# A change to a kernel

A Trainium2 kernel in raw Bass. Each change is traced through the code before it is run; then its result is given, and at the end why.

## The inputs

The reference program's inputs, by name, type and shape:

~~~text
x: float32 [32, 64, 128]
ctx_1024: float32 [32, 1601, 128]
mask_BxS2_bf1: bool [32, 1601]
L0_xattn_self_out_w: float32 [128, 128]
L0_xattn_self_out_b: float32 [128]
L0_xattn_cross_in_w: float32 [384, 128]
L0_xattn_cross_in_b: float32 [384]
L0_xattn_cross_out_w: float32 [128, 128]
L0_xattn_cross_out_b: float32 [128]
L0_xattn_ln1_g: float32 [128]
L0_xattn_ln1_b: float32 [128]
L0_xattn_ln2_g: float32 [128]
L0_xattn_ln2_b: float32 [128]
L0_xattn_ln3_g: float32 [128]
L0_xattn_ln3_b: float32 [128]
L0_xattn_ffn_w1: float32 [512, 128]
L0_xattn_ffn_b1: float32 [512]
L0_xattn_ffn_w2: float32 [128, 512]
L0_xattn_ffn_b2: float32 [128]
L0_attn_Wq: float32 [128, 128]
L0_attn_Wk: float32 [128, 128]
L0_attn_Wv: float32 [128, 128]
L0_attn_Wo: float32 [128, 128]
L0_attn_fmq_w: float32 [16, 16]
L0_attn_fmq_b: float32 [16]
L0_attn_fmk_w: float32 [16, 16]
L0_attn_fmk_b: float32 [16]
L0_attn_rms_w: float32 [16]
L0_ffn_Wr: float32 [128, 8]
L0_ffn_br: float32 [8]
L0_ffn_W1: float32 [8, 128, 192]
L0_ffn_b1: float32 [8, 192]
L0_ffn_W2: float32 [8, 192, 128]
L0_ffn_b2: float32 [8, 128]
L1_xattn_Wq: float32 [1024, 128]
L1_xattn_Wkv: float32 [2048, 128]
L1_xattn_Wout: float32 [128, 1024]
L1_xattn_b_out: float32 [128]
L1_attn_wq: float32 [128, 128]
L1_attn_bq: float32 [128]
L1_attn_wk: float32 [128, 128]
L1_attn_bk: float32 [128]
L1_attn_wv: float32 [128, 128]
L1_attn_bv: float32 [128]
L1_attn_wg: float32 [128, 128]
L1_attn_bg: float32 [128]
L1_attn_wo: float32 [128, 128]
L1_attn_bo: float32 [128]
L1_attn_wd: float32 [16, 128]
L1_attn_bd: float32 [16]
L1_attn_gamma: float32 [128]
L1_attn_beta: float32 [128]
L1_ffn_Wr: float32 [128, 8]
L1_ffn_br: float32 [8]
L1_ffn_W1: float32 [8, 128, 512]
L1_ffn_b1: float32 [8, 512]
L1_ffn_W2: float32 [8, 128, 512]
L1_ffn_b2: float32 [8, 512]
L1_ffn_W3: float32 [8, 512, 128]
L1_ffn_b3: float32 [8, 128]
~~~

## The kernel

This version passes the check below. Parts that the changes do not touch are left out, as marked.

~~~python
from contextlib import ExitStack
import numpy as np
import concourse.bass as bass
from concourse import mybir
P = 128
B, L, D = 32, 64, 128
S = 1601
PAIRS = B // 2
G = 4
GROUPS = PAIRS // G
H = 16
HD = D // H
HP = H // 2
LH = 8
LD = D // LH
XD = 64
HR = 32
HV = HD + 1
STEPS = 7
E = 8
# ... lines 21 to 23 left out
U1 = E * F1 // P
FT = F2 // P
TOPU = 5
PAD = 8 - TOPU
# ... lines 28 to 30 left out
LN2 = float(np.log(2.0))
KT = -(-S // P)
KL = S - (KT - 1) * P
F32 = mybir.dt.float32
BF16 = mybir.dt.bfloat16
U8 = mybir.dt.uint8
ALU = mybir.AluOpType
ACT = mybir.ActivationFunctionType
AX = mybir.AxisListType.X
STAGES = 9
def layout(items):
    at, n = {}, 0
    for name, w in items:
        at[name] = (n, w)
        n += w
    return at, n
# ... lines 47 to 58 stand in the diff
           ("den_a", L), ("den_b", L),
           ("causal", L), ("rot", P), ("cos", L), ("sin", L), ("cosq", L), ("sinq", L), ("dist", L), ("head4", 4)]
C_AT, C_N = layout(C_ITEMS)
def constants():
    p = np.arange(P)
    t = {}
    t["ident"] = np.eye(P)
    t["head8"] = (p[:, None] // HD == np.arange(H)[None])
    t["head16"] = (p[:, None] // LD == np.arange(LH)[None])
    t["stack"] = (p[:, None] % L == np.arange(L)[None])
    t["half"] = (p[:, None] // L == np.arange(2)[None])
    same = (p[:, None] // L == p[None] // L)
    t["avg64"] = same / L
    t["avg512"] = same / (L * HD)
    row = p % L
# ... lines 74 to 77 left out
    row = p % HR
# ... lines 79 to 82 left out
    for x in range(4):
        for h in range(4):
            a = HR * x + (HV * h if h < 3 else 0)
# ... lines 86 to 90 left out
    rot = np.zeros((P, P))
    rot[p[1::2], p[0::2]] = -1.0
    rot[p[0::2], p[1::2]] = 1.0
    t["rot"] = rot
# ... lines 95 to 101 left out
    t["dist"] = np.clip(np.arange(L)[None] - (p % L)[:, None], 0, None)
# ... lines 103 to 107 left out
def build(nc, A, out, stages=STAGES):
    ctx = ExitStack()
    with ctx:
        c = Shared()
        c.nc, c.A, c.out = nc, A, out
        c.sem = lambda name: ctx.enter_context(nc.semaphore(name))
        sb = lambda name, shape, dt=F32: ctx.enter_context(nc.sbuf_tensor(name, shape, dt))
        c.ps = ctx.enter_context(nc.psum_tensor("banks", [P, 8, 512], F32))
# ... lines 116 to 120 left out
        c.xT = sb("xT", [P, PAIRS + 1, D])
        c.o = sb("o", [P, PAIRS, D])
        c.fold = sb("fold", [P, H, D])
        c.foldv = sb("foldv", [P, H, D])
        c.one = sb("one", [P, 1])
# ... lines 126 to 128 left out
        c.eps = sb("eps", [P, 1])
        c.power = sb("minus_half", [P, 1])
        c.ARENA = 33000
        c.arena = sb("arena", [P, c.ARENA])
        def W(name, a=0, b=None):
            s, n = W_AT[name]
            return c.w[:, s + a:s + (n if b is None else b)]
        def R(name):
            s, n = R_AT[name]
            return c.r[:, s:s + n]
        def C(name):
            s, n = C_AT[name]
            return c.c[:, s:s + n]
        c.W, c.R, c.C = W, R, C
# ... lines 143 to 160 left out
def run_segment(c, parts, last):
    nc = c.nc
    before = []
    for m in parts:
        m.before, before = before, m.after
    with nc.Block() as block:
# ... lines 167 to 175 left out
        def _(sp):
# ... lines 177 to 183 left out
        def _(pe):
            run("pe", pe)
        @block.vector
        def _(dve):
            run("dve", dve)
        @block.scalar
        def _(act):
            run("act", act)
        @block.gpsimd
        def _(pool):
# ... lines 194 to 196 left out
        self.c, self.at = c, 0
    def f32(self, *shape):
        n = int(np.prod(shape))
        v = self.c.arena[:, self.at:self.at + n]
        self.at += n
        assert self.at <= self.c.ARENA, self.at
        if len(shape) > 1:
            names = "abcdef"[:len(shape)]
            v = v.rearrange(f"p ({' '.join(names)}) -> p {' '.join(names)}", **dict(zip(names[1:], shape[1:])))
        return v
# ... lines 207 to 215 left out
def nth(g, j, per=G):
    return g * per + (j + 1)
def spread(ap, n, axis=2):
    if axis == 2:
        return ap.unsqueeze(2).to_broadcast([P, ap.shape[1], n])
    return ap.unsqueeze(1).to_broadcast([P, n, ap.shape[1]])
def setup(c):
# ... lines 223 to 230 left out
    def pool(eng):
        eng.memset(c.xT[:, PAIRS, :], 0.0).then_inc(constant, 1)
        eng.memset(c.one[:], 1.0).then_inc(constant, 1)
        eng.memset(c.dec[:], -5.0 * LN2).then_inc(constant, 1)
        eng.memset(c.eps[:], EPS).then_inc(constant, 1)
        eng.memset(c.power[:], -0.5).then_inc(constant, 1)
    m.engines = dict(sp=sp, pool=pool)
    m.after = [(c.loaded, 64), (constant, 5)]
# ... lines 239 to 243 left out
def wait_if(eng, sem, value):
    if value > 0:
        eng.wait_ge(sem, value)
class Norm:
    def __init__(self, c, k, name, affine=None):
# ... lines 249 to 251 left out
        self.rstd = k.f32(G, 1)
        self.s_stats, self.s_mv, self.s_rstd = (c.sem(f"{name}_{n}") for n in ("stats", "mean_var", "rstd"))
# ... lines 254 to 258 left out
    def dve(self, eng, g, src, dst, wait=None):
# ... lines 260 to 289 left out
        self.var, self.rstd = k.f32(PAIRS), k.f32(PAIRS)
# ... lines 291 to 316 left out
        self.ps, self.ready = c.sem(f"{name}_psum"), c.sem(f"{name}_ready")
# ... lines 318 to 325 left out
class HeadMix:
    def __init__(self, c, k, name):
        self.c = c
        self.spread = k.f32(G, 2, H * L)
        self.pt = k.f32(G, 2 * 512)
# ... lines 331 to 351 left out
    def dve_values(self, eng, g):
        c = self.c
        for j in range(G):
            eng.wait_ge(self.s_vps, nth(g, j))
            half = c.C("half").unsqueeze(1).unsqueeze(3).to_broadcast([P, 2 * HP, 2, HD])
# ... lines 357 to 396 left out
def heads(ap, h=H):
    return ap.rearrange("p (h d) -> p h d", h=h)
def self_attention(c):
    m = Stage()
    k = Carver(c)
    xn, xT = k.f32(G, D), k.f32(G, D)
    sc = k.f32(G, H, L + PAD)
# ... lines 404 to 407 left out
    on, oT, t = k.f32(G, D), k.f32(G, D), k.f32(G, D)
# ... lines 409 to 441 left out
                eng.tensor_reduce(den[:, j, :], heads(pr[:, j, :]), AX, ALU.add).then_inc(s["sums"], 1)
# ... lines 443 to 500 left out
    m.after = [(turny.ready, PAIRS), (s["y_kept"], PAIRS)]
    return m
def cross_attention_0(c):
    m = Stage()
    scale = HD ** -0.5
# ... lines 506 to 516 left out
    mxp, mx = k.f32(2, 2, 2, 4), k.f32(4)
# ... lines 518 to 521 left out
    two = lambda n: [sem(f"{n}{i}") for i in range(2)]
# ... lines 523 to 536 left out
    flat = lambda a: a.rearrange("p s q -> p (s q)")
# ... lines 538 to 544 left out
    def sp(eng):
# ... lines 546 to 550 left out
        def spread_keys(i, b, sh):
            if sh == 0:
                eng.wait_ge(k_split, i * 8 + 4 * b + 4)
            wait_if(eng, st_ps, i * 28 + 14 * b + 7 * sh - 21)
            eng.wait_ge(k4_preset[b], 1)
            for s in (2 * sh, 2 * sh + 1):
                for t, src in ((0, kh), (1, kl), (2, kh)):
                    for rt in range(2):
                        to, at = L * rt + 2 * HD * t, L * rt + 2 * HD * s
                        eng.dma_start(k4[to:to + 2 * HD, b, s, 0:S], src[at:at + 2 * HD, 0:S])\
                           .then_inc(k4_loaded[b][sh], 16)
# ... lines 562 to 609 left out
    def pe(eng):
# ... lines 611 to 615 left out
        def keys(i, b, n):
# ... lines 617 to 621 left out
        def values(i, b, n):
            take_bank7((v_made, i * 8 + 4 * b + n + 1))
            for kt in range(4 * n, min(4 * n + 4, KT)):
                w = P if kt < KT - 1 else KL
                mm = eng.matmul(c.ps[0:w, 7, (kt % 4) * P:(kt % 4 + 1) * P], ctxT[:, b, kt * P:kt * P + w],
                                c.W("c_wv"), start=True, stop=True)
            mm.then_inc(v_ps, 1)
# ... lines 629 to 668 left out
        def scores(i, v, st):
            b, sh = v // 2, v % 2
            at = 7 * v + st
            if st == 0:
                eng.wait_ge(q4b_made, unit_no(i, v) + 1)
            wait_if(eng, p_made, i * 28 + at - 1)
            bank = 2 + 2 * (at % 2)
            for t2 in range(2 if st < STEPS - 1 else 1):
                kt = 2 * st + t2
                w = P if kt < KT - 1 else KL
                for s2 in range(2):
                    for rt in range(2):
                        h = slice(rt * L, rt * L + L)
                        mm = eng.matmul(c.ps[0:w, bank + rt, t2 * 256 + s2 * P:t2 * 256 + (s2 + 1) * P],
                                        k4[h, b, 2 * sh + s2, kt * P:kt * P + w], q4b[h, v % 2, s2, :],
                                        start=True, stop=True)
            mm.then_inc(st_ps, 1)
# ... lines 686 to 801 left out
        eng.tensor_copy(unit, c.C("ident")).then_inc(unit_made, 1)
# ... lines 803 to 837 left out
    def act(eng):
        def keys(i, b, n):
# ... lines 840 to 843 left out
        def values(i, b, n):
            eng.wait_ge(v_ps, i * 8 + 4 * b + n + 1)
            eng.wait_ge(v_preset, 1)
            kts = min(4, KT - 4 * n)
            w = P if n < 3 else KL
            o = v9[0:w, b, 4 * n * H * HV:(4 * n + kts) * H * HV].rearrange("p (h e) -> p h e", e=HV)[:, :, 0:HD]
            s = c.ps[0:w, 7, 0:kts * P].rearrange("p (h e) -> p h e", e=HD)
            eng.activation(o, s, ACT.Copy).then_inc(v_made, 1)
        def exps(i, v, st):
            at = 7 * v + st
            eng.wait_ge(st_ps, i * 28 + at + 1)
            bank = 2 + 2 * (at % 2)
# ... lines 856 to 878 left out
    m.after = [(f_out, PAIRS * UNITS)]
# ... lines 880 to 882 left out
def feed_forward(c):
# ... lines 884 to 910 left out
    def act(eng):
        for g in range(GROUPS):
            wait_if(eng, s["x_ready"], g * G)
            for j in range(G):
                eng.activation(oT[:, j, :], c.o[:, g * G + j, :], ACT.Identity,
                               bias=c.W("c_bv")).then_inc(s["o_copied"], 1)
# ... lines 917 to 943 left out
    m.after = [(s["x_ready"], PAIRS)]
    return m
def linear_attention(c):
# ... lines 947 to 949 left out
    xn, xT = k.f32(G, D), k.f32(G, D)
    qf, kf, v = k.f32(G, 2, P), k.f32(G, 2, P), k.f32(G, D)
    qs = k.f32(G, 2, 2, LH * L)
    at = k.f32(G, LH * L)
    sq, on, oT = k.f32(G, D), k.f32(G, D), k.f32(G, D)
# ... lines 955 to 993 left out
    def act(eng):
# ... lines 995 to 1000 left out
        for g in range(GROUPS):
            pre.act(eng, g)
            turn.act(eng, g, A_, rows(xT))
            for j in range(G):
                eng.wait_ge(s["proj"], nth(g, j))
                for dst, at_, b in ((qf, 0, "l_bq"), (kf, P, "l_bk")):
                    src = c.ps[:, 2 * j + 1, at_:at_ + P]
                    eng.activation(dst[:, j, 0, :], src, ACT.Exp, bias=c.W(b)).then_inc(s["features"], 1)
                    eng.activation(dst[:, j, 1, :], src, ACT.Exp, scale=-1.0,
                                   bias=nb[:, 0:1] if b == "l_bq" else nb[:, 1:2]).then_inc(s["features"], 1)
# ... lines 1011 to 1038 left out
                eng.tensor_reduce(ss[:, j, :], heads(sq[:, j, :], LH), AX, ALU.add).then_inc(s["sums"], 1)
# ... lines 1040 to 1051 left out
    m.after = [(s["x_ready"], PAIRS)]
    return m
def mixture(c, layer):
# ... lines 1055 to 1057 left out
    N = PAIRS
    if layer == 1:
        w1, w2, w3 = k.f32(E * F1), None, k.f32(2 * E * D)
        units, bias, router, row = U1, "m1_b1", "r1", "br1"
        need = lambda e: [(3 * e // 2, 2 * e), (3 * e // 2 + 1, 2 * e + 1)]
    else:
        w1, w2, w3 = k.f32(E * F2), k.f32(E * F2), k.f32(E * FT * D)
        units, bias, router, row = E * FT, "m2_b1", "r2", "br2"
        need = lambda e: [(e * FT + f, e * FT + f) for f in range(FT)]
    bo = k.f32(G * D)
    xn = k.f32(N, D)
    stats, mv, var, rstd = k.f32(N, 6), k.f32(N, 2), k.f32(N), k.f32(N)
# ... lines 1070 to 1075 left out
    gate = k.f32(2, G * P) if layer == 2 else None
# ... lines 1077 to 1082 left out
    xT = lambda g: c.xT[:, g * G:(g + 1) * G, :].rearrange("p i d -> p (i d)")
# ... lines 1084 to 1143 left out
    def act(eng):
# ... lines 1145 to 1152 left out
        for n in range(GROUPS * units):
# ... lines 1154 to 1160 left out
            else:
                wait_if(eng, s["hidden"], n - 1)
                eng.activation(gate[:, n % 2, :], c.ps[:, 2 * (n % 2), :], ACT.Silu,
                               bias=c.W(bias, u, u + 1)).then_inc(s["gate"], 1)
    def pool(eng):
        eng.wait_ge(s["mean_var"], N)
        eng.tensor_tensor(var, mv[:, :, 1], c.eps[:].to_broadcast([P, N]), ALU.add).then_inc(s["var"], 1)
        eng.wait_ge(s["var"], 1)
        eng.tensor_tensor(rstd, var, c.power[:].to_broadcast([P, N]), ALU.pow).then_inc(s["rstd"], 1)
# ... lines 1170 to 1186 left out
            eng.tensor_copy(pr[:, :, 0:E], lg).then_inc(s["probs"], 1)
        eng.tensor_reduce(sm, lg, AX, ALU.max).then_inc(s["max"], 1)
        eng.wait_ge(s["max"], 1)
        eng.tensor_tensor(lg, lg, spread(sm, E), ALU.subtract).then_inc(s["shifted"], 1)
        eng.wait_ge(s["exps"], 1)
        if layer == 1:
            eng.tensor_reduce(rs, ex, AX, ALU.add).then_inc(s["sums"], 1)
# ... lines 1194 to 1196 left out
            eng.tensor_tensor(pr[:, :, 0:E], ex, spread(sm, E), ALU.mult).then_inc(s["probs"], 1)
# ... lines 1198 to 1216 left out
            eng.tensor_reduce(rs, ex, AX, ALU.add).then_inc(s["sums"], 1)
# ... lines 1218 to 1256 left out
    m.after = [(s["out_added"], GROUPS * E), (s["bias_added"], GROUPS)]
# ... lines 1258 to 1260 left out
def queries_1(c):
# ... lines 1262 to 1264 left out
    xn = k.f32(G, D)
# ... lines 1266 to 1269 left out
    def pe(eng):
        eng.wait_ge(s["w_loaded"], 16)
        for a in range(2):
            if a == 1:
                eng.wait_ge(s["folded"], 4)
            for q in range(4):
                for h2 in range(2):
                    r = slice(h2 * XD, (h2 + 1) * XD)
                    for x in range(2):
                        hp = 2 * q + x
# ... lines 1280 to 1299 left out
    m.after = [(turn.ready, PAIRS), (s["folded"], 8)]
    return m
def cross_attention_1(c):
    m = Stage()
    scale = XD ** -0.5
    T = HP
# ... lines 1306 to 1312 left out
    pt = k.f32(2, KT, 2 * P)
    mx, nmx = k.f32(4, 2), k.f32(4, 1)
# ... lines 1315 to 1323 left out
    two = lambda n: [sem(f"{n}{i}") for i in range(2)]
# ... lines 1325 to 1328 left out
    shift, exps = sem("shift_ready"), sem("probs_ready")
    t_ps, t_act, t_dve = sem("turned_psum"), sem("turned_by_act"), sem("turned_by_dve")
    mixed, u_made = sem("mixed_pair"), sem("mix_copied")
    bias_ready, y_ps, recips, y_added = sem("bias_ready"), sem("y_psum"), sem("recips"), sem("y_added")
# ... lines 1333 to 1350 left out
    def pool(eng):
        one = lambda n: c.one[:].to_broadcast([P, n])
        for bt in range(B):
# ... lines 1354 to 1361 left out
            eng.tensor_scalar(hide[:, b, :], mrow8[:, b, 0:S], -1.0, -GONE, ALU.add, ALU.mult).then_inc(hidden, 1)
            eng.wait_ge(q_made, bt // 2 * 4 + 4)
            eng.tensor_tensor(qh[:, b, :], qf[:, b, :], one(H * L), ALU.mult).then_inc(q_high, 1)
            eng.wait_ge(q_high, bt + 1)
            eng.tensor_tensor(ql[:, b, :], qf[:, b, :], qh[:, b, :], ALU.subtract).then_inc(q_split, 1)
    def pe(eng):
# ... lines 1368 to 1372 left out
        def scores(g, half):
            b, hp = g // T % 2, g % T
            if hp == 0 and half == 0:
                eng.wait_ge(ctx_split, g // T + 1)
                eng.wait_ge(q_split, g // T + 1)
            wait_if(eng, taken[half], g)
            q = slice(hp * P, (hp + 1) * P)
            for n in (2 * half, 2 * half + 1):
                a, z = chunks[n]
                o = c.ps[:, n, 0:z - a]
                eng.matmul(o, qh[:, b, q], ch[:, b, a:z], start=True, stop=False)
                eng.matmul(o, qh[:, b, q], cl[:, b, a:z], start=False, stop=False)
                mm = eng.matmul(o, ql[:, b, q], ch[:, b, a:z], start=False, stop=True)
            mm.then_inc(scored[half], 1)
        def turn(g, gr):
            if gr == 0:
                eng.wait_ge(exps, g + 1)
# ... lines 1390 to 1398 left out
        def mix(p, half):
# ... lines 1400 to 1411 left out
            if half == 1:
                mm.then_inc(mixed, 1)
# ... lines 1414 to 1436 left out
        for g in range(TILES + LATE):
            bt, hp = g // T, g % T
# ... lines 1439 to 1457 left out
    def take(eng, copy, g, gr):
        eng.wait_ge(t_ps, 4 * g + gr + 1)
        p = g // 2
        wait_if(eng, mixed, p - 1)
        at = g % 2 * P
# ... lines 1463 to 1465 left out
        else:
            o, s = pt[0:KL, p % 2, KT - 1, at:at + P], c.ps[0:KL, 5, 0:P]
        return copy(o, s)
    def dve(eng):
        def maxima(g, half):
            a, z = halves[half]
            eng.wait_ge(scored[half], g + 1)
            if half == 0:
# ... lines 1474 to 1476 left out
            src = c.ps[:, 2 * half:2 * half + 2, :].rearrange("p x n -> p (x n)")[:, 0:z - a]
            settle(c, eng)
            eng.tensor_tensor_reduce(out=sm[:, g % 4, a:z], in0=src, in1=hide[:, g // T % 2, a:z], scale=1.0,
                                     scalar=-BIG, op0=ALU.add, op1=ALU.max,
                                     accum_out=mx[:, g % 4, half:half + 1]).then_inc(taken[half], 1)
            if half == 1:
                eng.wait_ge(taken[0], g + 1)
                eng.wait_ge(taken[1], g + 1)
                eng.tensor_scalar(nmx[:, g % 4, :], mx[:, g % 4, 0:1], mx[:, g % 4, 1:2], -scale, ALU.max,
                                  ALU.mult).then_inc(shift, 1)
# ... lines 1487 to 1491 left out
        def project(t):
            bt, hp = t // T, t % T
            b = bt % 2
            r = rden[:, b, hp:hp + 1]
            eng.wait_ge(exps, t + 1)
            eng.reciprocal(r, den[:, b, hp:hp + 1]).then_inc(recips, 1)
            eng.wait_ge(recips, t + 1)
            eng.wait_ge(y_ps, t // 2 + 1)
            if hp == 0:
# ... lines 1501 to 1506 left out
            eng.scalar_tensor_tensor(out=acc[:, b, :], in0=c.ps[:, 6, t % 2 * P:t % 2 * P + D], scalar=r, in1=before, op0=ALU.mult,
                                     op1=ALU.add).then_inc(y_added, 1)
        def final(bt):
# ... lines 1510 to 1512 left out
            eng.tensor_tensor(x, c.ps[b * L:(b + 1) * L, 6, 0:D], x, ALU.add).then_inc(out_made, 1)
        eng.tensor_scalar(first_acc, c.R("x_b"), c.C("half")[:, 0:1], None, ALU.mult).then_inc(bias_ready, 1)
# ... lines 1515 to 1518 left out
        for g in range(TILES + LATE):
            bt, hp = g // T, g % T
            if g + 1 < TILES:
                maxima(g + 1, 0)
            if hp in QUERY_SLOTS and bt % 2 == 1 and bt + 1 < B:
                queries(bt // 2 + 1, QUERY_SLOTS[hp])
            if hp == OUT_SLOT and 1 <= bt < B:
# ... lines 1526 to 1535 left out
    def act(eng):
        def exp(g):
            b, hp = g // T % 2, g % T
            eng.wait_ge(shift, g + 1)
            if hp == 0:
                wait_if(eng, recips, g - T)
            eng.activation(sm[:, g % 4, :], sm[:, g % 4, :], ACT.Exp, bias=nmx[:, g % 4, :], scale=scale,
                           accum_out=den[:, b, hp:hp + 1]).then_inc(exps, 1)
        def copy_mix(p):
            eng.wait_ge(mixed, p + 1)
            eng.activation(u[:, p % 2, :], c.ps[:, 7, 0:2 * P], ACT.Copy).then_inc(u_made, 1)
        exp(0)
        for g in range(TILES + 2):
            if g < TILES:
                take(eng, lambda o, s: eng.activation(o, s, ACT.Copy), g, 0).then_inc(t_act, 1)
                take(eng, lambda o, s: eng.activation(o, s, ACT.Copy), g, 1).then_inc(t_act, 1)
            if g + 1 < TILES:
                exp(g + 1)
            if g >= 3 and g % 2 == 1:
                copy_mix(g // 2 - 1)
    m.engines = dict(sp=sp, pool=pool, pe=pe, dve=dve, act=act)
    m.after = [(out_made, B)]
    return m
def rotary_attention(c):
    m = Stage()
    k = Carver(c)
    N = PAIRS
    xn, qT, gate, on = c.fold, c.foldv, c.y, c.o
    wqr, wkr, br = k.f32(D), k.f32(D), k.f32(2)
# ... lines 1565 to 1571 stand in the diff
    mx, rden = k.f32(2, H), k.f32(2, H)
# ... lines 1573 to 1614 stand in the diff
            wait_if(eng, s["rot_b"], 2 * g)
# ... lines 1616 to 1657 stand in the diff
            mm.then_inc(s["probs_psum"], 1)
# ... lines 1659 to 1673 stand in the diff
            eng.wait_ge(s["sqsum"], g + 1)
            wait_if(eng, s["oT"], g)
            eng.matmul(c.ps[:, 7, 0:G * H], c.C("avg512"), rs[:, 1, :], start=True, stop=True).then_inc(s["var_psum"], 1)
        def turn_heads(g):
            eng.wait_ge(s["gated"], g + 1)
            if g + 1 < GROUPS:
                eng.wait_ge(s["centred"], g + 2)
            else:
                eng.wait_ge(s["x_ready"], g)
            for j in range(G):
                mm = eng.transpose(c.ps[:, 7, j * P:(j + 1) * P], on[:, g * G + j, :], c.C("ident"))
            mm.then_inc(s["oT_psum"], 1)
# ... lines 1686 to 1692 stand in the diff
                                skip_group_check=True)
            mm.then_inc(s["out_psum"], 1)
        scores(0)
        for t in range(LAST):
            if t + 1 < N:
                scores(t + 1)
            if 1 <= t <= N:
                mix(t - 1)
            if t < N:
                turn(t)
            for g in range(GROUPS):
                if t == 4 * g + 6:
                    mean(g)
                if t == 4 * g + 8:
                    variance(g)
                if t == 4 * g + 11:
                    turn_heads(g)
                if t == 4 * g + 13:
                    project(g)
    def act(eng):
        eng.wait_ge(s["rot_psum"], 1)
        eng.activation(wqr, c.ps[:, 0, 0:D], ACT.Copy).then_inc(s["rot"], 1)
        eng.activation(wkr, c.ps[:, 0, D:2 * D], ACT.Copy).then_inc(s["rot"], 1)
        eng.activation(br, c.ps[:, 0, 2 * D:2 * D + 2], ACT.Copy).then_inc(s["rot"], 1)
        def spread_keys(g):
            eng.wait_ge(s["rotated"], g + 1)
            for h in range(4):
# ... lines 1720 to 1757 stand in the diff
        def copy(i):
            eng.wait_ge(s["probs_psum"], i + 1)
            wait_if(eng, s["mixed"], i - 1)
            eng.activation(pt[:, i % 2, :].rearrange("p (x n) -> p x n", x=2), c.ps[:, 4:6, :], ACT.Copy)\
               .then_inc(s["probs"], 1)
        for t in range(LAST + 1):
            if 1 <= t <= N:
                copy(t - 1)
# ... lines 1766 to 1773 stand in the diff
                    eng.activation(oT, c.ps[:, 7, :], ACT.Copy).then_inc(s["oT"], 1)
            if t < N:
                exps(t)
    def pool(eng):
        eng.memset(vals.rearrange("p i b h e d -> p (i b h e d)"), 0.0).then_inc(s["preset"], 1)
        eng.wait_ge(s["preset"], 1)
        for h2 in range(2):
            r = slice(h2 * L, (h2 + 1) * L)
            eng.memset(vals[r, :, :, :, h2, HD:HV].rearrange("p i b h d -> p (i b h) d"), 1.0).then_inc(s["preset"], 1)
        eng.wait_ge(s["preset"], 3)
        norms.pool(eng)
        def distances(i):
            eng.wait_ge(s["decay"], 1)
            wait_if(eng, s["scores"], i - 1)
# ... lines 1788 to 1803 stand in the diff
            norms.dve_apply(eng, g, lambda i: c.x[:, i, :], lambda i: xn[:, i, :])
        table = lambda n: spread(c.C(n), 2 * G, 1)
# ... lines 1806 to 1811 stand in the diff
            for n, f in ((0, "q"), (1, "")):
                eng.scalar_tensor_tensor(out=cols(tb[:, n, :]), in0=cols(c.ps[:, 2 * n + 1, :]), scalar=br[:, n:n + 1],
                                         in1=table("sin" + f), op0=ALU.add, op1=ALU.mult).then_inc(s["rot_b"], 1)
            eng.wait_ge(s["rot_a"], 2 * g + 2)
            eng.wait_ge(s["rot_b"], 2 * g + 2)
# ... lines 1817 to 1838 stand in the diff
            eng.reciprocal(rden[:, i % 2, :], view[:, :, HD]).then_inc(s["recips"], 1)
            eng.wait_ge(s["recips"], i + 1)
            eng.tensor_tensor(heads(on[:, i, :]), view[:, :, 0:HD], spread(rden[:, i % 2, :], HD), ALU.mult)\
               .then_inc(s["heads"], 1)
# ... lines 1843 to 1848 stand in the diff
            o = by_head(grp(on, g))
            eng.tensor_tensor(o, o, spread(c.ps[:, 7, 0:G * H], HD), ALU.subtract).then_inc(s["centred"], 1)
            eng.wait_ge(s["centred"], g + 1)
            eng.tensor_tensor(sq, grp(on, g), grp(on, g), ALU.mult).then_inc(s["squares"], 1)
            eng.wait_ge(s["squares"], g + 1)
            wait_if(eng, s["var_psum"], g)
            eng.tensor_reduce(rs[:, 1, :], by_head(sq), AX, ALU.add).then_inc(s["sqsum"], 1)
        def scale(g):
            o = grp(on, g)
            o3 = o.rearrange("p (i d) -> p i d", d=D)
            eng.wait_ge(s["rstd"], g + 1)
            eng.tensor_tensor(by_head(o), by_head(o), spread(rstd, HD), ALU.mult).then_inc(s["normed"], 1)
            eng.wait_ge(s["normed"], g + 1)
            eng.tensor_tensor(o3, o3, four(c.R("a_g")), ALU.mult).then_inc(s["g1"], 1)
# ... lines 1863 to 1868 stand in the diff
            eng.tensor_tensor(grp(c.x, g), c.ps[:, 7, :], grp(c.x, g), ALU.add).then_inc(s["x_ready"], 1)
        for t in range(LAST + 1):
            if 2 <= t < N + 2:
                divide(t - 2)
# ... lines 1873 to 1878 stand in the diff
                    centre(g)
                if t == 4 * g + 9:
                    scale(g)
                if t == 4 * g + 14:
                    add(g)
    m.engines = dict(pe=pe, dve=dve, act=act, pool=pool)
    m.after = [(s["x_ready"], GROUPS)]
    return m
def mixture_1(c):
    return mixture(c, 2)
_INS = ["x", "ctxT", "ctx", "mask", "weights", "rows", "consts", "m1w1", "m1w2", "m1bo", "m2w1", "m2w2", "m2w3", "m2bo", "xw"]
def kernel(**inputs):
    import numpy as _np
    import concourse.bacc as _bacc
    from concourse import mybir as _mybir
# ... lines 1894 to 1901 left out
    def per_item(a):
        z = _np.zeros((GROUPS, G, E, G, D), f)
# ... lines 1904 to 1906 left out
    def halves(a):
        z = _np.zeros((E, 2 * P, D), f)
        for e in range(E):
            at = e * F1 % P
            z[e, at:at + F1] = a[e]
        return rows_of(z.reshape(E * 2 * P, D))
# ... lines 1913 to 1930 left out
    w = dict(self_out=v["L0_xattn_self_out_w"].T, c_wq=wq, c_wk=ciw[D + kq].T, c_wv=ciw[2 * D:].T,
# ... lines 1932 to 1937 left out
             a_wq=v["L1_attn_wq"], a_wqT=v["L1_attn_wq"].T, a_wk=v["L1_attn_wk"], a_wkT=v["L1_attn_wk"].T,
             a_wv=v["L1_attn_wv"].T, a_wg=v["L1_attn_wg"].T, a_wo=v["L1_attn_wo"].T, a_wd=v["L1_attn_wd"].T,
# ... lines 1940 to 1942 left out
    r = dict(self_out_b="L0_xattn_self_out_b", c_out_b="L0_xattn_cross_out_b", ln1_g="L0_xattn_ln1_g",
             ln1_b="L0_xattn_ln1_b", ln2_g="L0_xattn_ln2_g", ln2_b="L0_xattn_ln2_b", ln3_g="L0_xattn_ln3_g",
             ln3_b="L0_xattn_ln3_b", ffn_b2="L0_xattn_ffn_b2", rms="L0_attn_rms_w", x_b="L1_xattn_b_out",
             a_bv="L1_attn_bv", a_bg="L1_attn_bg", a_bo="L1_attn_bo", a_g="L1_attn_gamma", a_b="L1_attn_beta",
             br1="L0_ffn_br", br2="L1_ffn_br", a_bd="L1_attn_bd")
    row = lambda a, n: _np.tile(a, n // a.shape[0])
    ctx = v["ctx_1024"]
    a = dict(
        x=v["x"], ctx=ctx, ctxT=_np.ascontiguousarray(ctx.transpose(0, 2, 1)),
        mask=v["mask_BxS2_bf1"].view(_np.uint8),
# ... lines 1953 to 1955 left out
        m1w1=v["L0_ffn_W1"].transpose(1, 0, 2).reshape(P, E * F1), m1w2=halves(v["L0_ffn_W2"]),
        m1bo=per_item(v["L0_ffn_b2"]), m2bo=per_item(v["L1_ffn_b3"]),
        m2w1=v["L1_ffn_W1"].transpose(1, 0, 2).reshape(P, E * F2), m2w2=v["L1_ffn_W2"].transpose(1, 0, 2).reshape(P, E * F2),
        m2w3=rows_of(v["L1_ffn_W3"].reshape(E * F2, D)),
        xw=_np.concatenate([rows_of(t) for t in (v["L1_xattn_Wq"], v["L1_xattn_Wkv"][:H * XD], v["L1_xattn_Wkv"][H * XD:],
# ... lines 1961 to 1972 left out
~~~

## The check

Each version is built for the chip and then run in the instruction-level simulator with its race detector on. The run must end, and the outputs must be finite and agree with the reference within bounds. A version can fail by a data race, a semaphore race, a deadlock, NaN or inf, wrong values, a read of memory that it has not written, or a refusal by the build. The simulator fills memory that was never written with NaN and refuses most reads of bytes that still belong to an earlier tile. The race detector takes semaphore waits and drains, with what follows from them, as order. Queue order serves between TensorE's matmuls and transposes, except in the row-tile case below; on another engine it does not order a compute instruction's write after an earlier compute instruction's read, whatever the distance. It also counts as data races, when nothing orders them, two engines on one PSUM bank and 32-partition quadrant, reads included; two matmuls from different row tiles of one tiling mode into one bank and quadrant; and two Pool instructions in which different Q7 cores both read or both write the same 16 partitions, the cores being counted from each operand's start partition. A wait on an engine's compute instruction covers its earlier compute instructions. Most reads of SBUF or PSUM bytes last written under another tensor's name are refused, padding included.

## Change 1, to the kernel above

~~~diff
--- before.py
+++ after.py
@@ -47,12 +47,12 @@
 W_ITEMS = [("self_out", D), ("c_wq", 4 * P), ("c_wk", P), ("c_wv", D), ("c_out", D), ("ffn1", F0), ("ffn2", F0),
            ("l_wq", D), ("l_wk", D), ("l_wv", D), ("l_wo", D), ("l_fq", D), ("l_fk", D),
            ("r1", E), ("r2", E), ("m1_b1", U1), ("m2_b1", E * FT), ("m2_b2", E * FT),
-           ("a_wq", D), ("a_wqT", D), ("a_wk", D), ("a_wkT", D), ("a_wv", D), ("a_wg", D), ("a_wo", D), ("a_wd", H),
+           ("a_wq", D), ("a_wqT", D), ("a_wk", D), ("a_wkT", D), ("a_wv", D), ("a_wg", D), ("a_wd", H), ("a_wo", D),
            ("c_bq", 4), ("c_bk", 1), ("c_bv", 1), ("ffn_b1", F0 // P), ("l_bq", 1), ("l_bk", 1), ("a_bq", 1), ("a_bk", 1)]
 W_AT, W_N = layout(W_ITEMS)
 R_ITEMS = [("self_out_b", D), ("c_out_b", D), ("ln1_g", D), ("ln1_b", D), ("ln2_g", D), ("ln2_b", D),
            ("ln3_g", D), ("ln3_b", D), ("ffn_b2", D), ("rms", D), ("x_b", D), ("a_bv", D), ("a_bg", D),
-           ("a_bo", D), ("a_g", D), ("a_b", D), ("br1", E), ("br2", E), ("a_bd", H)]
+           ("a_bd", H), ("a_bo", D), ("a_g", D), ("a_b", D), ("br1", E), ("br2", E)]
 R_AT, R_N = layout(R_ITEMS)
 C_ITEMS = [("ident", P), ("head8", H), ("head16", LH), ("stack", L), ("half", 2), ("avg64", P), ("avg512", P),
            ("low", 1), ("ones", 1), ("own", 2), ("shift", 2 * HD), ("diag", 4 * L), ("num_a", L), ("num_b", L),
@@ -1565,7 +1565,8 @@
     norms = Norms(c, k, "ra_pre")
     kT, ta, tb = k.f32(2, G * D), k.f32(2, G * D), k.f32(2, G * D)
     keys = k.f32(N, 2, 4, L)
-    xm, ge = k.f32(2, G * D), k.f32(2, G * D)
+    dz = k.f32(2, G * H)
+    ge = c.fold
     vals = k.f32(N, 2, HP, 2, HV)
     dk = k.f32(N, H)
     dd, sc, pt = k.f32(2, H * L), k.f32(2, H * L), k.f32(2, 2 * 512)
@@ -1573,42 +1574,60 @@
     rs, vr, rstd = k.f32(2, G * H), k.f32(G * H), k.f32(G * H)
     sq, oT = k.f32(G * D), k.f32(G * D)
     s = {n: c.sem(f"ra_{n}") for n in (
-        "rot_psum", "rot", "preset", "turned", "xT", "mean_psum", "mean", "proj", "rot_a", "rot_b", "rotated", "keys",
-        "gate_psum", "gate_e", "gate_e1", "gate_r", "gate", "decay_psum", "decay_e", "decay_e1", "decay_p", "decay_x",
+        "rot_psum", "rot", "preset", "turned", "xT", "proj", "rot_a", "rot_b", "rotated", "keys",
+        "gate_psum", "gate_z", "gate_e", "gate_e1", "gate_r", "gate", "decay_z", "decay_psum", "decay_e", "decay_e1", "decay_p", "decay_x",
         "decay", "values_psum", "values", "dist", "scores", "max", "shifted", "exps", "probs_psum", "probs", "mixed",
-        "recips", "heads", "rowsum", "mu_psum", "centred", "squares", "sqsum", "var_psum", "var", "rstd", "normed",
+        "recips", "heads", "biased", "rowsum", "mu_psum", "centred", "squares", "sqsum", "var_psum", "logs", "rstd", "normed",
         "g1", "g2", "gated", "oT_psum", "oT", "out_psum", "x_ready")}
     grp = lambda buf, g: buf[:, g * G:(g + 1) * G, :].rearrange("p i d -> p (i d)")
     by_head = lambda a: a.rearrange("p (h d) -> p h d", d=HD)
     four = lambda row: row.unsqueeze(1).to_broadcast([P, G, D])
     LAST = N + 11
+    GW = D + H
+    QUAD = (0, 2, 1, 3)
+    at, _ = R_AT["a_bg"]
+    gate_bias = c.r[:, at:at + GW].unsqueeze(1).to_broadcast([P, 2, GW])
+    gate_ps = c.ps[:, 6:8, 0:2 * GW].rearrange("p x (j n) -> p x j n", j=2)
     def pe(eng):
         for n, (w, b) in enumerate((("a_wq", "a_bq"), ("a_wk", "a_bk"))):
             eng.matmul(c.ps[:, 0, n * D:(n + 1) * D], c.W(w), c.C("rot"), start=True, stop=True)
             mm = eng.matmul(c.ps[:, 0, 2 * D + n:2 * D + n + 1], c.C("rot"), c.W(b), start=True, stop=True)
         mm.then_inc(s["rot_psum"], 1)
-        def values(g, x):
-            bank = 4 + x
-            eng.matmul(c.ps[:, bank, :], c.C("ident"), four(c.R("a_bv")), start=True, stop=False, skip_group_check=True)
-            for j in (2 * x, 2 * x + 1):
+        def gates(g):
+            wait_if(eng, s["gate_e"], g)
+            wait_if(eng, s["gate_z"], g)
+            wait_if(eng, s["decay_z"], g)
+            eng.wait_ge(s["xT"], g + 1)
+            for x in range(2):
+                eng.matmul(c.ps[:, 6 + x, 0:2 * GW], c.C("ident"), gate_bias, start=True, stop=False, skip_group_check=True)
+                for j in range(2):
+                    mm = eng.matmul(c.ps[:, 6 + x, j * GW:(j + 1) * GW], c.xT[:, g * G + 2 * x + j, :],
+                                    c.W("a_wg", 0, GW), start=False, stop=True, skip_group_check=True)
+            mm.then_inc(s["gate_psum"], 1)
+        def decays(g):
+            eng.wait_ge(s["decay_z"], g + 1)
+            eng.matmul(c.ps[:, 5, g * G * H:(g + 1) * G * H], c.C("avg64"), dz[:, g % 2, :], start=True, stop=True)\
+               .then_inc(s["decay_psum"], 1)
+        def values(g):
+            wait_if(eng, s["values"], 4 * g)
+            for j in range(G):
                 for b in range(2):
+                    at = (j % 2) * 2 * D + b * D
                     for h2 in range(2):
-                        at = (j % 2) * 2 * D + b * D
-                        mm = eng.matmul(c.ps[h2 * L:(h2 + 1) * L, bank, at:at + D],
-                                        c.xT[:, g * G + j, b * L:(b + 1) * L], c.W("a_wv"), start=False, stop=True,
-                                        skip_group_check=True)
+                        mm = eng.matmul(c.ps[h2 * L:(h2 + 1) * L, 6 + j // 2, at:at + D],
+                                        c.xT[:, g * G + j, b * L:(b + 1) * L], c.W("a_wv"), start=True, stop=True)
             mm.then_inc(s["values_psum"], 1)
         for g in range(GROUPS):
-            wait_if(eng, s["values"], 4 * g)
+            wait_if(eng, s["xT"], g)
             for j in range(G):
                 i = g * G + j
                 eng.wait_ge(norms.ready, i + 1)
                 mm = eng.transpose(c.ps[:, 4, j * P:(j + 1) * P], xn[:, i, :], c.C("ident"))
             mm.then_inc(s["turned"], 1)
-            for j in range(G):
-                mm = eng.matmul(c.ps[:, 5, j * P:(j + 1) * P], xn[:, g * G + j, :], c.C("avg64"), start=True, stop=True)
-            mm.then_inc(s["mean_psum"], 1)
-            eng.wait_ge(s["xT"], g + 1)
+            gates(g)
+            if g > 0:
+                decays(g - 1)
+        for g in range(GROUPS):
             if g == 0:
                 eng.wait_ge(s["rot"], 3)
             wait_if(eng, s["rot_a"], 2 * g)
@@ -1616,42 +1635,37 @@
             for n, w in enumerate((c.W("a_wqT"), wqr, c.W("a_wkT"), wkr)):
                 mm = eng.matmul(c.ps[:, n, :], w, grp(c.xT, g), start=True, stop=True)
             mm.then_inc(s["proj"], 1)
-            wait_if(eng, s["gate"], g)
-            eng.matmul(c.ps[:, 7, :], c.C("ident"), four(c.R("a_bg")), start=True, stop=False, skip_group_check=True)
-            for j in range(G):
-                mm = eng.matmul(c.ps[:, 7, j * D:(j + 1) * D], c.xT[:, g * G + j, :], c.W("a_wg"), start=False, stop=True,
-                                skip_group_check=True)
-            mm.then_inc(s["gate_psum"], 1)
-            eng.wait_ge(s["mean"], g + 1)
-            for j in range(G):
-                o = c.ps[:, 6, (g * G + j) * H:(g * G + j + 1) * H]
-                eng.matmul(o, c.C("ident"), c.R("a_bd"), start=True, stop=False)
-                mm = eng.matmul(o, xm[:, g % 2, j * P:(j + 1) * P], c.W("a_wd"), start=False, stop=True)
-            mm.then_inc(s["decay_psum"], 1)
-            for x in range(2):
-                values(g, x)
+            if g == 0:
+                decays(GROUPS - 1)
+                eng.wait_ge(s["gate_e"], GROUPS)
+                eng.wait_ge(s["gate_z"], GROUPS)
+            values(g)
         def scores(i):
-            wait_if(eng, s["shifted"], i)
+            wait_if(eng, s["shifted"], i - 1)
             eng.wait_ge(s["dist"], 2 * i + 2)
             eng.wait_ge(s["rotated"], i // G + 1)
             eng.wait_ge(s["keys"], 4 * (i // G) + 4)
             if i == 0:
                 eng.wait_ge(s["rot_b"], 2 * GROUPS)
-            for r in range(4):
-                eng.matmul(c.ps[:, r, 0:4 * L], c.C("ident"), dd[:, i % 2, r * 4 * L:(r + 1) * 4 * L], start=True, stop=False,
-                           skip_group_check=True)
-            for b in range(2):
-                for r in range(4):
-                    h = slice(HR * r, HR * r + HR)
-                    mm = eng.matmul(c.ps[b * L:(b + 1) * L, r, 0:4 * L], qT[h, i, b * L:(b + 1) * L],
-                                    keys[h, i, b].rearrange("p h q -> p (h q)"), start=False, stop=True,
-                                    skip_group_check=True)
+            bank = 2 * (i % 2)
+            for y in range(2):
+                at = slice(y * 4 * L, (y + 1) * 4 * L)
+                for x in range(2):
+                    r = 2 * y + x
+                    eng.matmul(c.ps[:, bank + x, at], c.C("ident"), dd[:, i % 2, r * 4 * L:(r + 1) * 4 * L], start=True,
+                               stop=False, skip_group_check=True)
+                for b in range(2):
+                    for x in range(2):
+                        h = slice(HR * (2 * y + x), HR * (2 * y + x) + HR)
+                        mm = eng.matmul(c.ps[b * L:(b + 1) * L, bank + x, at], qT[h, i, b * L:(b + 1) * L],
+                                        keys[h, i, b].rearrange("p h q -> p (h q)"), start=False, stop=True,
+                                        skip_group_check=True)
             mm.then_inc(s["scores"], 1)
         def turn(i):
             eng.wait_ge(s["exps"], i + 1)
             eng.wait_ge(s["probs"], i)
             if i == 0:
-                eng.wait_ge(s["values"], 4 * GROUPS)
+                eng.wait_ge(s["decay_e"], 1)
             for hp in range(HP):
                 mm = eng.transpose(c.ps[:, 4 + hp // 4, (hp % 4) * P:(hp % 4 + 1) * P], sc[:, i % 2, hp * P:(hp + 1) * P],
                                    c.C("ident"))
@@ -1659,15 +1673,18 @@
         def mix(i):
             eng.wait_ge(s["probs"], i + 1)
             wait_if(eng, s["heads"], i)
-            for hp in range(HP):
+            if i == 0:
+                eng.wait_ge(s["values"], 4 * GROUPS)
+            for n in range(HP):
+                hp = 2 * QUAD[n // 2] + n % 2
                 for b in range(2):
                     mm = eng.matmul(c.ps[b * L:(b + 1) * L, 6, hp * 2 * HV:(hp + 1) * 2 * HV],
-                                    pt[:, i % 2, hp * P + b * L:hp * P + (b + 1) * L],
+                                    pt[:, i % 2, n * P + b * L:n * P + (b + 1) * L],
                                     vals[:, i, b, hp].rearrange("p h d -> p (h d)"), start=True, stop=True)
             mm.then_inc(s["mixed"], 1)
         def mean(g):
             eng.wait_ge(s["rowsum"], g + 1)
-            wait_if(eng, s["var"], g)
+            wait_if(eng, s["logs"], g)
             wait_if(eng, s["x_ready"], g - 1)
             eng.matmul(c.ps[:, 7, 0:G * H], c.C("avg512"), rs[:, 0, :], start=True, stop=True).then_inc(s["mu_psum"], 1)
         def variance(g):
@@ -1686,7 +1703,7 @@
         def project(g):
             eng.wait_ge(s["oT"], g + 1)
             if g + 1 < GROUPS:
-                eng.wait_ge(s["var"], g + 2)
+                eng.wait_ge(s["logs"], g + 2)
             eng.matmul(c.ps[:, 7, :], c.C("ident"), four(c.R("a_bo")), start=True, stop=False, skip_group_check=True)
             for j in range(G):
                 mm = eng.matmul(c.ps[:, 7, j * D:(j + 1) * D], oT[:, j * P:(j + 1) * P], c.W("a_wo"), start=False, stop=True,
@@ -1720,38 +1737,45 @@
                 eng.activation(keys[:, g * G:(g + 1) * G, :, h, :].rearrange("p i b q -> p (i b) q"),
                                kT[:, g % 2, :].rearrange("p (x q) -> p x q", q=L), ACT.Copy,
                                scale=c.C("head4")[:, h:h + 1]).then_inc(s["keys"], 1)
-        for g in range(GROUPS):
-            eng.wait_ge(s["turned"], g + 1)
-            eng.activation(grp(c.xT, g), c.ps[:, 4, :], ACT.Copy).then_inc(s["xT"], 1)
-            eng.wait_ge(s["mean_psum"], g + 1)
-            wait_if(eng, s["decay_psum"], g - 1)
-            eng.activation(xm[:, g % 2, :], c.ps[:, 5, :], ACT.Copy).then_inc(s["mean"], 1)
-            eng.wait_ge(s["gate_psum"], g + 1)
-            wait_if(eng, s["gate_r"], g - 1)
-            eng.activation(ge[:, g % 2, :], c.ps[:, 7, :], ACT.Exp, scale=-1.0).then_inc(s["gate_e"], 1)
-            eng.wait_ge(s["gate_e"], g + 1)
-            eng.activation(ge[:, g % 2, :], ge[:, g % 2, :], ACT.Identity, bias=c.one[:, 0:1]).then_inc(s["gate_e1"], 1)
+        def evict_values(g):
             eng.wait_ge(s["preset"], 3)
+            eng.wait_ge(s["values_psum"], g + 1)
             for x in range(2):
-                eng.wait_ge(s["values_psum"], 2 * g + x + 1)
                 at = g * G + 2 * x
                 for h2 in range(2):
                     r = slice(h2 * L, (h2 + 1) * L)
                     eng.activation(vals[r, at:at + 2, :, :, h2, 0:HD].rearrange("p i b h d -> p (i b h) d"),
-                                   c.ps[r, 4 + x, :].rearrange("p (n e d) -> p n e d", e=2, d=HD)[:, :, h2, :],
+                                   c.ps[r, 6 + x, :].rearrange("p (n e d) -> p n e d", e=2, d=HD)[:, :, h2, :],
                                    ACT.Copy).then_inc(s["values"], 1)
-            if g > 0:
-                spread_keys(g - 1)
+        def add_one(g):
+            eng.wait_ge(s["gate_e"], g + 1)
+            eng.activation(grp(ge, g), grp(ge, g), ACT.Identity, bias=c.one[:, 0:1]).then_inc(s["gate_e1"], 1)
+        two = lambda buf, g: grp(buf, g).rearrange("p (x j d) -> p x j d", x=2, j=2)
+        for g in range(GROUPS):
+            eng.wait_ge(s["turned"], g + 1)
+            eng.activation(grp(c.xT, g), c.ps[:, 4, :], ACT.Copy).then_inc(s["xT"], 1)
+            eng.wait_ge(s["gate_psum"], g + 1)
+            wait_if(eng, s["decay_psum"], g - 1)
+            eng.activation(dz[:, g % 2, :].rearrange("p (x j h) -> p x j h", x=2, j=2), gate_ps[:, :, :, D:GW],
+                           ACT.Copy).then_inc(s["decay_z"], 1)
+            eng.activation(two(ge, g), gate_ps[:, :, :, 0:D], ACT.Exp, scale=-1.0).then_inc(s["gate_e"], 1)
+            eng.activation(two(gate, g), gate_ps[:, :, :, 0:D], ACT.Copy).then_inc(s["gate_z"], 1)
         flat = dk.rearrange("p i h -> p (i h)")
         eng.wait_ge(s["decay_psum"], GROUPS)
-        eng.activation(flat, c.ps[:, 6, 0:N * H], ACT.Exp, scale=-1.0).then_inc(s["decay_e"], 1)
+        eng.activation(flat, c.ps[:, 5, 0:N * H], ACT.Exp, scale=-1.0).then_inc(s["decay_e"], 1)
         eng.wait_ge(s["decay_e"], 1)
         eng.activation(flat, flat, ACT.Identity, bias=c.one[:, 0:1]).then_inc(s["decay_e1"], 1)
-        spread_keys(GROUPS - 1)
+        evict_values(0)
+        spread_keys(0)
         eng.wait_ge(s["decay_p"], 1)
         eng.activation(flat, flat, ACT.Exp, scale=-8.0 * LN2, bias=c.dec[:, 0:1]).then_inc(s["decay_x"], 1)
         eng.wait_ge(s["decay_x"], 1)
         eng.activation(flat, flat, ACT.Ln, scale=-1.0, bias=c.one[:, 0:1]).then_inc(s["decay"], 1)
+        for g in range(1, GROUPS):
+            evict_values(g)
+            spread_keys(g)
+        for g in range(GROUPS):
+            add_one(g)
         def exps(i):
             eng.wait_ge(s["shifted"], i + 1)
             eng.activation(sc[:, i % 2, :], sc[:, i % 2, :], ACT.Exp).then_inc(s["exps"], 1)
@@ -1766,8 +1790,10 @@
             for g in range(GROUPS):
                 if t == 4 * g + 9:
                     eng.wait_ge(s["var_psum"], g + 1)
-                    wait_if(eng, s["rstd"], g)
-                    eng.activation(vr, c.ps[:, 7, 0:G * H], ACT.Identity, bias=c.eps[:, 0:1]).then_inc(s["var"], 1)
+                    wait_if(eng, s["normed"], g)
+                    eng.activation(vr, c.ps[:, 7, 0:G * H], ACT.Ln, bias=c.eps[:, 0:1]).then_inc(s["logs"], 1)
+                    eng.wait_ge(s["logs"], g + 1)
+                    eng.activation(rstd, vr, ACT.Exp, scale=-0.5).then_inc(s["rstd"], 1)
                 if t == 4 * g + 12:
                     eng.wait_ge(s["oT_psum"], g + 1)
                     wait_if(eng, s["out_psum"], g)
@@ -1788,16 +1814,8 @@
             for x in range(2):
                 eng.tensor_tensor(heads(dd[:, i % 2, x * 512:(x + 1) * 512], LH), spread(c.C("dist"), LH, 1),
                                   spread(dk[:, i, x * LH:(x + 1) * LH], L), ALU.mult).then_inc(s["dist"], 1)
-        distances(0)
-        distances(1)
-        for t in range(LAST + 1):
-            for g in range(GROUPS):
-                if t == 4 * g + 9:
-                    eng.wait_ge(s["var"], g + 1)
-                    wait_if(eng, s["normed"], g)
-                    eng.tensor_tensor(rstd, vr, c.power[:].to_broadcast([P, G * H]), ALU.pow).then_inc(s["rstd"], 1)
-            if t + 2 < N:
-                distances(t + 2)
+        for i in range(N):
+            distances(i)
     def dve(eng):
         norms.dve_stats(eng, lambda i: c.x[:, i, :])
         for g in range(GROUPS):
@@ -1806,6 +1824,7 @@
         cols = lambda a: a.rearrange("p (x q) -> p x q", q=L)
         for g in range(GROUPS):
             eng.wait_ge(s["proj"], g + 1)
+            wait_if(eng, s["rotated"], g)
             for n, b, f in ((0, "a_bq", "q"), (1, "a_bk", "")):
                 eng.scalar_tensor_tensor(out=cols(ta[:, n, :]), in0=cols(c.ps[:, 2 * n, :]), scalar=c.W(b),
                                          in1=table("cos" + f), op0=ALU.add, op1=ALU.mult).then_inc(s["rot_a"], 1)
@@ -1817,22 +1836,24 @@
             wait_if(eng, s["keys"], 4 * (g - 1))
             eng.tensor_tensor(grp(qT, g), ta[:, 0, :], tb[:, 0, :], ALU.add)
             eng.tensor_tensor(kT[:, g % 2, :], ta[:, 1, :], tb[:, 1, :], ALU.add).then_inc(s["rotated"], 1)
+            if g == 1:
+                flat = dk.rearrange("p i h -> p (i h)")
+                eng.wait_ge(s["decay_e1"], 1)
+                eng.reciprocal(flat, flat).then_inc(s["decay_p"], 1)
+        def open_gate(g):
             eng.wait_ge(s["gate_e1"], g + 1)
-            eng.reciprocal(ge[:, g % 2, :], ge[:, g % 2, :]).then_inc(s["gate_r"], 1)
+            eng.reciprocal(grp(ge, g), grp(ge, g)).then_inc(s["gate_r"], 1)
             eng.wait_ge(s["gate_r"], g + 1)
-            eng.tensor_tensor(grp(gate, g), c.ps[:, 7, :], ge[:, g % 2, :], ALU.mult).then_inc(s["gate"], 1)
-        flat = dk.rearrange("p i h -> p (i h)")
-        eng.wait_ge(s["decay_e1"], 1)
-        eng.reciprocal(flat, flat).then_inc(s["decay_p"], 1)
+            eng.wait_ge(s["gate_z"], g + 1)
+            eng.tensor_tensor(grp(gate, g), grp(gate, g), grp(ge, g), ALU.mult).then_inc(s["gate"], 1)
         def shift(i):
-            view = c.ps[:, 0:4, 0:4 * L].rearrange("p r (h q) -> p r h q", q=L)
+            bank = 2 * (i % 2)
+            view = c.ps[:, bank:bank + 2, :].rearrange("p x (h q) -> p (x h) q", q=L)
             eng.wait_ge(s["scores"], i + 1)
-            eng.tensor_reduce(mx[:, i % 2, :].rearrange("p (r h) -> p r h", r=4), view, AX, ALU.max).then_inc(s["max"], 1)
+            eng.tensor_reduce(mx[:, i % 2, :], view, AX, ALU.max).then_inc(s["max"], 1)
             eng.wait_ge(s["max"], i + 1)
             wait_if(eng, s["probs_psum"], i - 1)
-            eng.tensor_tensor(sc[:, i % 2, :].rearrange("p (r h q) -> p r h q", r=4, q=L), view,
-                              mx[:, i % 2, :].rearrange("p (r h) -> p r h", r=4).unsqueeze(3).to_broadcast([P, 4, 4, L]),
-                              ALU.subtract).then_inc(s["shifted"], 1)
+            eng.tensor_tensor(heads(sc[:, i % 2, :]), view, spread(mx[:, i % 2, :], L), ALU.subtract).then_inc(s["shifted"], 1)
         def divide(i):
             view = c.ps[:, 6, 0:H * HV].rearrange("p (h e) -> p h e", e=HV)
             eng.wait_ge(s["mixed"], i + 1)
@@ -1843,6 +1864,9 @@
         def sums(g):
             eng.wait_ge(s["heads"], 4 * g + 4)
             wait_if(eng, s["mu_psum"], g)
+            o3 = grp(on, g).rearrange("p (i d) -> p i d", d=D)
+            eng.tensor_tensor(o3, o3, four(c.R("a_bv")), ALU.add).then_inc(s["biased"], 1)
+            eng.wait_ge(s["biased"], g + 1)
             eng.tensor_reduce(rs[:, 0, :], by_head(grp(on, g)), AX, ALU.add).then_inc(s["rowsum"], 1)
         def centre(g):
             eng.wait_ge(s["mu_psum"], g + 1)
@@ -1863,6 +1887,7 @@
             eng.wait_ge(s["g1"], g + 1)
             eng.tensor_tensor(o3, o3, four(c.R("a_b")), ALU.add).then_inc(s["g2"], 1)
             eng.wait_ge(s["g2"], g + 1)
+            eng.wait_ge(s["gate"], g + 1)
             eng.tensor_tensor(o, o, grp(gate, g), ALU.mult).then_inc(s["gated"], 1)
         def add(g):
             eng.wait_ge(s["out_psum"], g + 1)
@@ -1873,6 +1898,8 @@
             if t < N:
                 shift(t)
             for g in range(GROUPS):
+                if t == g + 1:
+                    open_gate(g)
                 if t == 4 * g + 5:
                     sums(g)
                 if t == 4 * g + 7:
~~~

### Trace

1. Hunks in order.
- Layouts: `a_wd` now follows `a_wg`; `a_bd` follows `a_bg`.
- Buffers: `xm` is gone, `dz` is new, and `ge` becomes `c.fold`.
- Semaphores: `mean_psum`, `mean` and `var` go; `gate_z`, `decay_z`, `biased` and `logs` come. New names are `GW`, `QUAD`, `gate_bias`, `gate_ps`.
- PE: `gates` (banks 6, 7), `decays` (bank 5), `values` (banks 6, 7), and two loops over groups. `scores` alternates bank pairs 0-1 and 2-3. `turn` and `mix` waits change, and `mix` has a new order.
- ACT: new group loop, `evict_values`, `add_one`, and Ln/Exp for `rstd`.
- Pool: a plain loop of distances. DVE: a `rotated` wait, `open_gate`, a new `shift` view, and the bias added in `sums`.

2. Layout. `c.W("a_wg", 0, GW)` takes columns s to s+144, which is `a_wg` (128) then `a_wd` (16). `gate_bias` takes 144 columns from `a_bg`, so it ends with `a_bd`. The host packing lines are left out; the dictionaries there are keyed by name. The widths agree: two items of 144 make 288 columns in a 512-column bank.

3. Decay algebra. Before, tokens were averaged and then multiplied by `a_wd`. Now `a_wd` and its bias come first, then `avg64`. Averaging is linear and keeps a constant bias, so the values agree. `dz` is laid out x, j, h, which is 64 columns per group. `decays` writes bank 5 at `g * G * H`, and ACT reads `0:N * H` as `dk` order i, h. That matches.

4. Does `ge` destroy `xn`, both being `c.fold`? ACT writes `grp(ge, g)` after `gate_psum` g+1. PE issued `gates(g)` after the transposes of group g, and ACT has also waited for `turned` g+1. The mean matmul, the other reader of `xn`, is removed. DVE wrote those items before `norms.ready`. Nothing else printed touches group g of `xn`, so the overlay holds.

5. First PE loop, g=0: transposes to bank 4, wait `xT` 1, gate matmuls in banks 6 and 7. ACT reads `dz`, `ge`, `gate` out of them. g=1: wait `xT` 1, transposes, then `gates(1)` waits `gate_e` 1, `gate_z` 1, `decay_z` 1, which are all three readers. `decays(0)` waits `decay_z` 1. g=3 at ACT waits `decay_psum` 2 before rewriting `dz[:, 1]`; `decays(1)` was issued in PE trip 2. No cycle appears.

6. Accumulation in `gates`: the bias matmul with `start=True` covers columns 0:288, then two `start=False` products add to columns 0:144 and 144:288. Each bank gets one clear, so the bits stay set as the skill page on PSUM requires.

7. Second loop, g=0: projection waits `rot` 3, `decays(3)` waits `decay_z` 4, then `gate_e` 4 and `gate_z` 4 release banks 6 and 7. ACT waits `decay_psum` 4, does `decay_e` and `decay_e1`, evicts values 0 and spreads keys 0 (needs `rotated` 1). It then waits `decay_p`, which DVE gives at g=1. DVE g=1 needs `proj` 2, whose PE waits are `rot_a` 2 and `rot_b` 2. These come from DVE g=0, so there is no circle. DVE g=2 waits `keys` 4, from `spread_keys(0)`, already done. g=3 waits `keys` 8, from the ACT loop at g=1, which needs `values_psum` 2 and `rotated` 2. It closes.

8. `values(g)` waits `values` 4g; ACT gives four per group. The `start=True` matmuls write disjoint columns or partition halves with no later accumulation, so clears do no harm. Contraction is over 128 rows, so no row tiles arise. `a_bv` is now missing from values: probabilities multiplied by `rden` sum to one, so adding it in `sums` gives the same result. `sums(g)` waits `heads` 4g+4 before adding and `biased` g+1 before reducing.

9. `ta` and `tb` on DVE: group g rewrites them after reads in g-1. `wait_if(eng, s["rotated"], g)` covers both adds, the later add carrying the increment. `dk` in place: `decay_e1`, `decay_p`, `decay_x`, each waited for.

10. `scores`: bank pair 2*(i%2). Trip 0 uses banks 0 and 1, trip 1 banks 2 and 3, trip 2 banks 0 and 1 after `shifted` 1, trip 15 banks 2 and 3 after `shifted` 14, meaning `shift(13)` is done. Projection readers are covered by `rot_b` 2*GROUPS. `mx[:, i % 2]` is rewritten after `scores` i+1, which follows PE's wait for `shifted` i-1, so the read in `shift(i-2)` is ordered.

11. Do different row tiles share a bank and quadrant? r=0 (y=0) and r=2 (y=1) both write bank+0, on both partition halves, in different columns. Between them stand the identity matmuls of y=1, with 128 contraction rows, over the full array and into that same bank. They are in another tiling mode, where queue order serves, so r=0 is before the identity and the identity before r=2. Within one y, x=0 and x=1 go to different banks. The chain closes through the identity with `dd`. The y=1 clear reaches the y=0 columns, whose sums are complete by then and lose only bits.

12. Head order. `sc` slot (x, y, h) holds r = 2y+x. Slots 0, 1, 2, 3 are r = 0, 2, 1, 3, which is `QUAD`. `mix` reads `pt` at n and uses `vals` and output at `hp = 2 * QUAD[n // 2] + n % 2`: n=2 gives hp 4, n=5 gives hp 3, n=7 gives hp 7. This matches. The view merges x (step 512) with eight heads of 64, legal as one stride.

13. Banks 4 and 5 at `turn(0)`: the last bank 4 read is `xT` 4, already waited for. The bank 5 reader is `decay_e`, waited for at i==0. `mix(0)` waits `values` 16, freeing banks 6 and 7; `mean(0)` comes later at t=6.

14. Gate: all `add_one` calls precede `exps(0)` on ACT and wait `gate_e`. DVE `open_gate` at t=1..4 waits `gate_e1`, `gate_r`, `gate_z`; `scale` waits `gate` g+1, first at t=9. Neither blocks.

15. `rstd`: Ln reads bank 7 and increments `logs`; Exp waits `logs` g+1. Next trip waits `normed` g, which DVE gave after waiting `rstd` g, so both `vr` and `rstd` are free. `mean(g)` waits `logs` g, `project` waits `logs` g+2, same trips as the old `var`. exp(-0.5 ln(v+eps)) equals the old power. ACT alone now writes `rstd`, and no `var`, `mean` or `xm` use remains in the printed lines.

16. Pool: `distances(i)` waits `scores` i-1, so `dd[:, i % 2]` is free after scores(i-2). Trips 0 and 1 need only `decay`.

17. The semaphore count grows by one; the total lies in unprinted lines. Space shrinks by 2*512*2 floats less 128.

18. Weighing: no fault was found. The riskiest access is r=2 into the bank that r=0 just wrote, closed by the identity matmul with `start=True` between them. The remaining doubt is how the detector treats that chain, and the unseen packing. The forecast is a pass.

Verdict before the run: it passes the check (chance of passing: 82 in 100).

### Result

The version failed with a data race.

~~~text
PsumBankConflict: PSUM bank conflict (core 0): PE WRITE(banks) and the earlier PE WRITE(banks) both use PSUM bank 0, partitions 0-31, and nothing orders them: the earlier instruction is PE instruction #19370 and engine PE is only synchronized with PE instructions through #19351. PSUM collision: two Tensor Engine matmuls from different row tiles (stationary operands at SBUF partitions 0 and 64, tiling mode 32x64) write the same PSUM bank quadrant (partitions 0-63 and 0-63) without ordering. The PE array runs different row tiles of one tiling mode concurrently; on trn2 this is NRT error 1004 (PSUM_COLLISION) at 4 or more fp32 columns per matmul and silently wrong sums at 1-2 columns.
Prior Instruction I-44160 :  PE Matmult out=[dt.float32@banks_set:[[4096, 64], [1, 256]]] in=[dt.float32@arena_set+3490:[[33000, 32], [1, 256]], dt.float32@foldv_set:[[2048, 32], [1, 64]]] start_tensor_calc=False stop_tensor_calc=True tile_size=(32, 64) tile_position=(0, 0) 
Current Instruction I-44166 :  PE Matmult out=[dt.float32@banks_set+256:[[4096, 64], [1, 256]]] in=[dt.float32@arena_set+2115490:[[33000, 32], [1, 256]], dt.float32@foldv_set+131072:[[2048, 32], [1, 64]]] start_tensor_calc=False stop_tensor_calc=True tile_size=(32, 64) tile_position=(64, 0) 
~~~

## Trying a fix

The prior matmul I-44160 writes bank 0 at column 0 with `qT` from partition 0: r=0, y=0, b=0 of `scores(0)`. The current I-44166 writes column 256 with `qT` from partition 64 (131072 = 64 * 2048): r=2, y=1. Both have tile size 32x64. The line `bank + x` gives r and r+2 one bank; before, each r had its own. The identity matmul between them supplies no completion wait, and the detector counts none. r=1 and r=3 share `bank + 1` alike. A repair must order the y=0 products before those of y=1 by a wait or an explicit drain while keeping the bank pairs. Each half can increment `scores`, with PE waiting for the previous half; this needs no new semaphore. The counts at Pool and DVE must then double.

~~~diff
--- before.py
+++ after.py
@@ -1651,4 +1651,5 @@
             for y in range(2):
                 at = slice(y * 4 * L, (y + 1) * 4 * L)
+                wait_if(eng, s["scores"], 2 * i + y)
                 for x in range(2):
                     r = 2 * y + x
@@ -1661,5 +1662,5 @@
                                         keys[h, i, b].rearrange("p h q -> p (h q)"), start=False, stop=True,
                                         skip_group_check=True)
-            mm.then_inc(s["scores"], 1)
+                mm.then_inc(s["scores"], 1)
         def turn(i):
             eng.wait_ge(s["exps"], i + 1)
@@ -1811,5 +1812,5 @@
         def distances(i):
             eng.wait_ge(s["decay"], 1)
-            wait_if(eng, s["scores"], i - 1)
+            wait_if(eng, s["scores"], 2 * (i - 1))
             for x in range(2):
                 eng.tensor_tensor(heads(dd[:, i % 2, x * 512:(x + 1) * 512], LH), spread(c.C("dist"), LH, 1),
@@ -1850,5 +1851,5 @@
             bank = 2 * (i % 2)
             view = c.ps[:, bank:bank + 2, :].rearrange("p x (h q) -> p (x h) q", q=L)
-            eng.wait_ge(s["scores"], i + 1)
+            eng.wait_ge(s["scores"], 2 * i + 2)
             eng.tensor_reduce(mx[:, i % 2, :], view, AX, ALU.max).then_inc(s["max"], 1)
             eng.wait_ge(s["max"], i + 1)
~~~

Before y=1 of trip i, PE waits for `scores` 2i+1, which covers every y=0 product; before y=0 it waits for 2i. Each wait counts only increments already issued, so no cycle arises. Pool waits for 2(i-1) and DVE for 2i+2, the end of the same trips as before. Later increments are ordered after the counted ones, since all sit on PE matmuls, which complete in order. The remaining risk is a second fault later in the stage that this one hid; it weighs moderately. Chance of passing: 85 in 100.

The patched version passed the check.

The run confirms that the wait for `scores` 2i+1 before y=1 removes the conflict and that the doubled counts fit; nothing was run on a chip. The patch cures the fault and keeps the bank pairs. The wait for 2i before y=0 was not tested alone. The banks do not need it, since neighbouring items use different bank pairs.

## Why change 1 failed

Matmuls from different row tiles of one tiling mode that write one PSUM bank and quadrant need a wait or a drain, or an order that follows from these, between them. The rule comes from the check and the PSUM page. Before the change, a separate bank for each r protected these lines.

That page measures error 1004 for two row tiles of one mode at 4 or more columns, and here there are 256. Here a full-array matmul stands between the two, and no run on a chip is shown, so harm on a chip is left open.

The trace in hindsight. Step 11 went wrong. It found the right pair and quadrant, then closed on "They are in another tiling mode, where queue order serves, so r=0 is before the identity and the identity before r=2." That built a transitive order out of queue order, though the check grants queue order "except in the row-tile case below" and takes waits and drains, with what follows from them, as order. The PSUM page says of row tiles that it is up to software to synchronize them. The failing `scores` had no wait after its opening ones, and the row starts follow from `HR * (2 * y + x)`. That sufficed to forecast a data race. Step 18 even named this access as the riskiest and left "how the detector treats that chain" as a doubt, yet gave 82.

Step 10 checked bank reuse between items against `shifted`, and the earlier projection readers against `rot_b`. That holds, but says nothing within one item. The patched version keeps those waits and adds the missing order inside the item.

To carry over. When matmuls from row tiles are repacked into fewer PSUM banks, list the row start, bank and quadrant of each; two different row tiles of one tiling mode in one bank and quadrant need a semaphore wait or a drain between them, or an order that follows from these, and an intervening full-array matmul does not count as one for this check.
